# A change to a kernel

A Trainium2 kernel in raw Bass. Each change is traced through the code before it is run; then its result is given, and at the end why.

## The inputs

From the reference program:

~~~python
kernel_name = 'mk_prb_d1_jaxref_r8_18aa20'
~~~

The reference program's inputs, by name, type and shape:

~~~text
L0_attn_x: float32 [2, 1024, 256]
L0_attn_wq_down: float32 [256, 192]
L0_attn_wq_nope: float32 [192, 2048]
L0_attn_wq_rope: float32 [192, 1024]
L0_attn_wkv_down: float32 [256, 64]
L0_attn_wv_up: float32 [64, 3072]
L0_attn_wk_nope: float32 [64, 2048]
L0_attn_wk_rope: float32 [64, 1024]
L0_attn_wo: float32 [3072, 256]
L0_ffn_gate_w: float32 [32, 256]
L0_ffn_w_gate_proj: float32 [32, 96, 256]
L0_ffn_w_up_proj: float32 [32, 96, 256]
L0_ffn_w_down_proj: float32 [32, 256, 96]
~~~

## The kernel

This version passes the check below. Parts that the changes do not touch are left out, as marked.

~~~python
import numpy as np
import concourse.bass as bass
import concourse.mybir as mybir
from contextlib import ExitStack
F32 = mybir.dt.float32
F32R = mybir.dt.float32r
ALU = mybir.AluOpType
ACT = mybir.ActivationFunctionType
AXX, AXXY = mybir.AxisListType.X, mybir.AxisListType.XY
B, T, C = 2, 1024, 256
N = B * T
H, DN, DR = 16, 128, 64
D = DN + DR
QR, KVR = 192, 64
E, I, TOPK = 32, 96, 8
P = 128
NT = N // P
CH = 512
NCH = N // CH
TPC = CH // P
# ... lines 21 to 26 left out
def ge(engine, semaphore, value):
    if not isinstance(value, int) or value > 0:
        engine.wait_ge(semaphore, value)
def tensors(nc, ctx, specs):
    return [ctx.enter_context(nc.sbuf_tensor(name, shape, dt)) for name, shape, dt in specs]
def fold_nope(nc, raw_a, out):
    qn = raw_a[:, 0:512].rearrange("p (e n) -> p e n", e=2)
    kn = raw_a[:, 512:640].rearrange("p (e n) -> p e n", e=2)
    for part in range(2):
        for at, e in ((0, 1), (64, 0)):
            mm = nc.tensor.matmul(out[:, part * P + at:part * P + at + 64], qn[:, e, part * P:(part + 1) * P],
                                  kn[:, e, :], start=True, stop=True)
    return mm
def prepare(nc, d, keep):
    ctx = ExitStack()
    with ctx:
        ident = keep["ident"]
        x, xn, wl, wkg, stats, mv, var, std, rinv, tmp = tensors(nc, ctx, [
            ("x", [P, NT, C], F32), ("xn", [P, NT, C], F32),
            ("wl", [P, 2, 3 * P], F32), ("wkg", [P, 2, KVR + E], F32),
            ("stats", [P, NT, 6], F32), ("mv", [P, NT, 2], F32), ("var", [P, NT], F32), ("std", [P, NT], F32),
            ("rinv", [P, NT], F32), ("rtmp", [P, NT], F32)])
        xT, = tensors(nc, ctx, [("xT", [P, 2, N], F32)])
        ps_t = [[ctx.enter_context(nc.psum_tensor(f"ps_t{h}{k}", [P, CH], F32)) for k in range(2)] for h in range(2)]
        ps_l = [ctx.enter_context(nc.psum_tensor(f"ps_l{k}", [P, CH], F32)) for k in range(3)]
        ps_n = ctx.enter_context(nc.psum_tensor("ps_n", [P, CH], F32))
# ... lines 53 to 59 stand in the diff
        hi_copied, lo_done, ahead_loaded, xT_stored = sem("hi_copied"), sem("lo_done"), sem("ahead_loaded"), sem("xT_stored")
        misc_ready, rope_in, rope_sin, rope_sum, hi_done, latent_lo, rope_lo = (
            keep[n] for n in ("misc_ready", "rope_in", "rope_sin", "rope_sum", "hi_done", "latent_lo", "rope_lo"))
        t1, qhi, qlo, khi = keep["t1"], keep["qhi0"], keep["qlo0"], keep["khi"][0]
        sh = keep["xtf"][:, :, :].rearrange("p k (g c) -> p (k g) c", c=CH)
        first_banks = {"QR0": ps_t[0][1], "KR0": ps_t[1][0], "QL0": ps_t[1][1]}
        block = ctx.enter_context(nc.Block())
        xv = d["x"].rearrange("(n p) c -> p n c", p=P)
        @block.sync
        def _(sp):
            for g in range(NCH):
                sp.dma_start(x[:, g * TPC:(g + 1) * TPC, :], xv[:, g * TPC:(g + 1) * TPC, :]).then_inc(x_loaded[g], 16)
                if g == 0:
                    sp.dma_start(wl[:, :, :], d["wl"]).then_inc(weights_loaded, 16)
                if g == 1:
                    sp.dma_start(wkg[:, :, :], d["wkg"]).then_inc(wkg_loaded, 16)
                if g == 2:
                    sp.dma_start(keep["raw_a"][:, :], d["a"][0]).then_inc(a_first_loaded, 16)
# ... lines 78 to 89 stand in the diff
            def normalise(g):
                tiles = range(g * TPC, (g + 1) * TPC)
                q = slice(g * TPC, (g + 1) * TPC)
                dve.wait_ge(x_loaded[g], 16)
                for t in tiles:
                    nc.vector.bn_stats(stats[:, t, :], x[:, t, :]).then_inc(stats_done, 1)
                dve.wait_ge(stats_done, TPC * (g + 1))
                for t in tiles:
                    nc.vector.bn_aggr(mv[:, t, :], stats[:, t, :]).then_inc(aggregated, 1)
                dve.wait_ge(aggregated, TPC * (g + 1))
                nc.vector.tensor_scalar(var[:, q], mv[:, q, 1], EPS, None, ALU.add).then_inc(norm_step, 1)
# ... lines 101 to 103 left out
                nc.vector.tensor_tensor(tmp[:, q], rinv[:, q], rinv[:, q], ALU.mult).then_inc(norm_step, 1)
                dve.wait_ge(norm_step, 6 * g + 3)
                nc.vector.tensor_tensor(tmp[:, q], tmp[:, q], var[:, q], ALU.mult).then_inc(norm_step, 1)
                dve.wait_ge(norm_step, 6 * g + 4)
                nc.vector.tensor_scalar(tmp[:, q], tmp[:, q], -0.5, 1.5, ALU.mult, ALU.add).then_inc(norm_step, 1)
# ... lines 109 to 129 left out
            def split_first_weights():
                dve.wait_ge(a_first_loaded, 16)
                raw = keep["raw_a"][:, 640:1024]
# ... lines 133 to 138 left out
            def rotate_first():
# ... lines 140 to 144 left out
                for n in range(2):
                    dve.wait_ge(rope_in, 2 * n + 2)
                    nc.vector.tensor_tensor(sh[:, n, :], sh[:, n, :], keep["sinv"][:, 0:CH], ALU.mult).then_inc(rope_sin, 1)
                for n in range(2):
                    dve.wait_ge(rope_sin, n + 1)
                    nc.vector.tensor_tensor(t1[:, n, :], t1[:, n, :], sh[:, n, :], ALU.add).then_inc(rope_sum, 1)
            def first_latent_low():
                ps = first_banks["QL0"]
                dve.wait_ge(hi_done, 2)
                nc.vector.tensor_tensor(qlo[1][0:64, 0:CH], ps[0:64, :], qhi[1][0:64, 0:CH].bitcast(F32), ALU.subtract).then_inc(latent_lo, 1)
                nc.vector.tensor_tensor(qlo[0][64:P, 0:CH], ps[64:P, :], qhi[0][64:P, 0:CH].bitcast(F32), ALU.subtract).then_inc(latent_lo, 1)
# ... lines 156 to 162 left out
            low_parts(2)
            rotate_first()
            first_latent_low()
# ... lines 166 to 173 stand in the diff
                nc.gpsimd.tensor_tensor(qlo[e][rows, 0:CH], t1[rows, 0, :], qhi[e][rows, 0:CH].bitcast(F32), ALU.subtract).then_inc(rope_lo, 1)
            pool.wait_ge(rope_lo, 2)
        @block.scalar
        def _(act):
            act.dma_start(ident[:, :], d["ident"]).then_inc(ident_loaded, 16)
# ... lines 179 to 181 left out
            def take_xT(g):
                act.wait_ge(transposed, 2 * TPC * (g + 1))
                for k in range(2):
                    nc.scalar.activation(xT[:, k, g * CH:(g + 1) * CH], ps_t[g % 2][k][:, :], ACT.Copy).then_inc(xT_ready, 1)
# ... lines 186 to 204 left out
            def first_latent_hi():
                act.wait_ge(misc_ready, 3)
                ps = first_banks["QL0"]
                nc.scalar.activation(qhi[1][0:64, 0:CH], ps[0:64, :], ACT.Copy).then_inc(hi_done, 1)
                nc.scalar.activation(qhi[0][64:P, 0:CH], ps[64:P, :], ACT.Copy).then_inc(hi_done, 1)
            def first_rope_hi(n):
                to = khi if n else qhi
# ... lines 212 to 242 left out
        def _(pe):
# ... lines 244 to 251 left out
            def latents(g):
                s = slice(g * CH, (g + 1) * CH)
                pe.wait_ge(xT_ready, 2 * (g + 1))
                for m, lows in ((2, 3), (0, 4), (1, 5)):
                    ge(pe, lo_done, 5 * (g - 1) + lows if g else 0)
                    ge(pe, hi_copied, 7 * (g - 1) + lows if g else 0)
                    for k in range(2):
                        mm = nc.tensor.matmul(ps_l[m][:, :], wl[:, k, m * P:(m + 1) * P], xT[:, k, s], start=k == 0, stop=k == 1)
                    mm.then_inc(latent_ready, 1)
            def natural(g):
                ge(pe, hi_copied, 7 * g)
                for j in range(TPC):
                    for k in range(2):
                        mm = nc.tensor.matmul(ps_n[:, j * (KVR + E):(j + 1) * (KVR + E)], xT[:, k, (g * TPC + j) * P:(g * TPC + j + 1) * P],
                                              wkg[:, k, :], start=k == 0, stop=k == 1)
                mm.then_inc(natural_ready, 1)
            def project_first():
# ... lines 269 to 273 left out
                for name, passes in (
# ... lines 275 to 277 left out
                    for n, (w, moving) in enumerate(passes):
                        mm = nc.tensor.matmul(first_banks[name][:, :], w, moving, start=n == 0, stop=n == len(passes) - 1)
# ... lines 280 to 291 left out
            fold_nope(nc, keep["raw_a"], ps_t[0][0]).then_inc(folded, 1)
# ... lines 293 to 298 left out
ROUND = 1024
UNITS = ROUND // CH
SLOTS = 3
# ... lines 302 to 307 stand in the diff
        source = d["wT"][bass.ds(turn * TURN_EXPERTS + expert, 1), :].broadcast_to([end - first, ROUND])
        sp.dma_start(to[first:end, :], source).then_inc(loaded, 16)
ROUTED = 16 * 2
TILES = T // P
# ... lines 312 to 315 left out
def misc_order(first=False, last=False):
# ... lines 317 to 365 left out
U = 2 * TILES
# ... lines 367 to 370 left out
def attend(nc, d, keep):
    ctx = ExitStack()
    with ctx:
        khi, klo, kvn = keep["khi"], keep["klo"], keep["kvn"]
        qhi, qlo = ([keep[f"q{w}0"], [ctx.enter_context(nc.sbuf_tensor(f"q{w}1{e}", [P, T], F32R)) for e in range(2)]] for w in ("hi", "lo"))
        cosv, sinv, ident, raw_a, raw_b = (keep[n] for n in ("cosv", "sinv", "ident", "raw_a", "raw_b"))
        causal, rhi, rlo, lhi, llo = (keep[n] for n in ("causal", "rhi", "rlo", "lhi", "llo"))
        rest, shifted, top, total = tensors(nc, ctx, [
            ("rest", [P, NT, E], F32), ("shifted", [P, NT, E], F32), ("top", [P, NT, 8], F32), ("total", [P, NT], F32)])
        logits, w2 = keep["logits"], keep["w2"]
        bhi, blo = tensors(nc, ctx, [("bhi", [P, 256], F32R), ("blo", [P, 256], F32R)])
        sh = keep["xtf"][:, :, :].rearrange("p k (g c) -> p (k g) c", c=CH)
        t1 = keep["t1"]
        rec, on, ohi, olo = tensors(nc, ctx, [
            ("rec", [P, CH], F32), ("on", [P, CH], F32), ("ohi", [P, CH], F32R), ("olo", [P, CH], F32R)])
        wst = t1[0:E, :, :].rearrange("p g c -> p (g c)")
        prob = [[ctx.enter_context(nc.sbuf_tensor(f"prob{par}{e}", [P, (TILES - 1 + par) * P], F32)) for e in range(2)] for par in range(2)]
        pt = [ctx.enter_context(nc.sbuf_tensor(f"pt{par}", [P, 2, TILES - 1 + par, P], F32)) for par in range(2)]
        nm, lsum, linv = tensors(nc, ctx, [("nm", [P, 2], F32), ("lsum", [P, 2, TPC, 2], F32), ("linv", [P, 2, TPC, 2], F32)])
        yacc = keep["yacc"]
        bank = lambda name: ctx.enter_context(nc.psum_tensor(name, [P, CH], F32))
        ps_s = [ctx.enter_context(nc.psum_tensor(f"ps_s{e}", [P, 2, CH], F32)) for e in range(2)]
        ps_t = [bank(f"ps_t{x}") for x in range(2)]
        ps_o, ps_x = bank("ps_o"), bank("ps_x")
        start_banks = {"QR1": ps_s[0][:, 1, :], "KR1": ps_s[1][:, 1, :], "QL1": ps_o}
        def bank_of(b, name):
            if b is None:
                return start_banks[name]
            return ps_s[SPARE[name]][:, 1, :] if name in SPARE else ps_x
        sem = lambda name: ctx.enter_context(nc.semaphore(name))
        a_loaded, b_loaded = sem("a_loaded"), sem("b_loaded")
        route_step, route_exp = sem("route_step"), sem("route_exp")
        scores_ready, max_done, exp_done, pv_done = sem("scores_ready"), sem("max_done"), sem("exp_done"), sem("pv_done")
        turned, copied = [sem(f"turned{x}") for x in range(2)], [sem(f"copied{x}") for x in range(2)]
        misc_ready = keep["misc_ready"]
        a_split, b_split = keep["a_split"], sem("b_split")
        w_rows, w_stored = sem("w_rows"), sem("w_stored")
        rope_in, rope_sin, rope_sum, hi_done, latent_lo, rope_lo = (
            keep[n] for n in ("rope_in", "rope_sin", "rope_sum", "hi_done", "latent_lo", "rope_lo"))
        linv_done, widened, rec_copied, on_done, ohi_done, olo_done, y_added = (sem("linv_done"), sem("widened"), sem("rec_copied"), sem("on_done"),
                                                                       sem("ohi_done"), sem("olo_done"), sem("y_added"))
# ... lines 412 to 462 left out
        def _(pe):
            def side(i, b, name, products):
                held = None if b is None else misc_predecessor(i, b, name)
# ... lines 466 to 471 left out
            def fold_b(i, b):
# ... lines 473 to 475 left out
                def products(out):
                    for e in range(2):
                        for h in range(2):
                            mm = nc.tensor.matmul(out[64 * e:64 * e + 64, 0:C], vt[:, e, h, :], wo[:, e, h, :], start=h == 0, stop=h == 1)
                    return mm
                side(i, b, "B", products)
            def project(i, b, name, p, to_b):
# ... lines 483 to 492 left out
                def products(out):
                    for n, (w, x) in enumerate(passes):
                        mm = nc.tensor.matmul(out[:, :], w, x, start=n == 0, stop=n == len(passes) - 1)
                    return mm
                side(i, b, name, products)
            def scores(i, b, t, e, half):
# ... lines 499 to 508 left out
                if t == TPC and half == 1:
                    held = ("KR1" if e else "QR1") if not is_last(i, b) else "W1" if e else "W3"
# ... lines 511 to 517 left out
                mm = nc.tensor.matmul(out[:, 0:width], qlo[b][e][:, q], khi[b][e][:, kk], start=False, stop=True, skip_group_check=True)
                if diagonal:
                    mm.then_inc(scores_ready, 1)
            def turn(s, t, e, g):
# ... lines 522 to 525 left out
                for at, j in enumerate(groups_of(t)[g]):
                    mm = nc.tensor.transpose(ps_t[x][:, at * P:(at + 1) * P], prob[t % 2][e][:, j * P:(j + 1) * P], ident[:, :])
                mm.then_inc(turned[x], 1)
            def values(s, b, t):
# ... lines 530 to 535 left out
                at = slice(t % TPC * P, (t % TPC + 1) * P)
                for j in range(t + 1):
                    for e in range(2):
                        mm = nc.tensor.matmul(ps_o[64 * e:64 * e + 64, at], kvn[:, b * 8 + j, :], pt[t % 2][:, e, j, :], start=j == 0, stop=j == t)
                        if j == t:
                            mm.then_inc(pv_done, 1)
            def turn_weights(i, b, name):
                g = int(name[1])
                pe.wait_ge(route_step, 2 * NT + 6)
                def products(out):
                    for j in range(TPC):
                        mm = nc.tensor.transpose(out[0:E, j * P:(j + 1) * P], w2[:, g * TPC + j, :], ident[:, :])
                    return mm
                side(i, b, name, products)
            def spread(out):
                for t in range(TPC):
                    mm = nc.tensor.transpose(out[:, t * P:(t + 1) * P], rec[:, t * P:(t + 1) * P], ident[:, :])
                return mm
            def reciprocals(i, b, name, s, c):
# ... lines 555 to 564 stand in the diff
                side(i, b, name, lambda out: out_products(out, m))
            def body(i):
                for b in range(B):
                    s = i * 2 + b
# ... lines 569 to 650 left out
                project(0, None, name, 0, 0)
            pairs_loop(pe, body)
            s, t = 2 * PAIRS - 1, TILES - 1
# ... lines 654 to 665 stand in the diff
        @block.scalar
        def _(act):
            def exponent(s, t, e):
                u = s * U + 2 * t + e
                act.wait_ge(max_done, u + 1)
                before, old = (s, t - 2) if t >= 2 else (s - 1, t + TILES - 2)
                taken = before * TURNS_PER_S + turns_before(old) + 1
                if old >= TPC:
                    ge(act, turned[1], taken + e)
# ... lines 675 to 678 left out
                nc.scalar.activation(prob[t % 2][e][:, 0:len(halves) * width].rearrange("p (h k) -> p h k", k=width),
                                     ps_s[e][:, 0:len(halves), 0:width], ACT.Exp, bias=nm[:, e:e + 1], scale=-1.0,
                                     accum_out=lsum[:, t // TPC, t % TPC, e:e + 1]).then_inc(exp_done, 1)
# ... lines 682 to 697 left out
            def latent_hi(i, b, c, to_b):
                act.wait_ge(misc_ready, misc(i, b, f"QL{c}") + 1)
                ps = bank_of(b, f"QL{c}")
# ... lines 701 to 703 left out
            def rope_hi(s, c, to_b, which=(0, 1)):
                cs = slice(c * CH, (c + 1) * CH)
                for k in which:
                    g, to = 2 * c + k, khi if k else qhi
# ... lines 708 to 710 left out
            def out_hi(s, c, last_y):
# ... lines 712 to 714 left out
                nc.scalar.activation(ohi[:, :], on[:, :], ACT.Copy).then_inc(ohi_done, 1)
            def store_turned(i, b, g):
                act.wait_ge(misc_ready, misc(i, b, f"W{g}") + 1)
                act.wait_ge(rope_lo, 8 * B * PAIRS)
                nc.scalar.activation(wst[:, g * CH:(g + 1) * CH], bank_of(b, f"W{g}")[0:E, :], ACT.Copy).then_inc(w_rows, 1)
            def body(i):
                for b in range(B):
                    s = i * 2 + b
                    earlier = b == 1 or not is_first(i)
                    more = not is_last(i, b)
                    for t in range(TILES):
# ... lines 726 to 729 left out
                        if t == 2 and earlier:
                            last = misc(i, 0, "Y1") if b else misc(i, 0, "QR0") - 1
                            out_hi(s - 1, 1, last)
# ... lines 733 to 738 stand in the diff
                            take_turned(sp, tp, 0, 0)
                        if t == TPC + 1:
                            take_reciprocals(misc(i, b, "L0"), bank_of(b, "L0"))
                        if t == TPC:
                            widen(s, 0)
                        if more and t == TILES - 1:
                            rope_hi(s + 1, 1, 1 - b, (0, 1) if is_last(i) else (0,))
                        if more and t == 2:
# ... lines 747 to 754 left out
                        if more and t in (TPC - 1, TPC):
                            rope_hi(s + 1, 0, 1 - b, (t - TPC + 1,))
                        if earlier and t == 0 and more:
# ... lines 758 to 769 stand in the diff
                            act.wait_ge(route_step, NT + 1)
                            nc.scalar.activation(shifted[:, :, :], shifted[:, :, :], ACT.Exp).then_inc(route_exp, 1)
            latent_hi(0, None, 1, 0)
            pairs_loop(act, body)
            s, t = 2 * PAIRS - 1, TILES - 1
# ... lines 775 to 780 left out
        def _(dve):
            def rope_products(i, b, name, s):
                c = int(name[2])
                g = 2 * c + (name[0] == "K")
                ps = bank_of(b, name)
# ... lines 786 to 789 left out
            def latent_low(i, b, c, s, to_b):
                ps = bank_of(b, f"QL{c}")
# ... lines 792 to 818 left out
            def take_turned(s, t, e, g):
# ... lines 820 to 823 left out
                nc.vector.tensor_copy(pt[t % 2][:, e, blocks[0]:blocks[-1] + 1, :].rearrange("p j q -> p (j q)"),
                                      ps_t[1][:, 0:len(blocks) * P]).then_inc(copied[1], 1)
            def invert(s, c):
                dve.wait_ge(exp_done, s * U + (c + 1) * 2 * TPC)
                ge(dve, rec_copied, s * 2 + c - 1)
                nc.vector.reciprocal(linv[:, c, :, :], lsum[:, c, :, :]).then_inc(linv_done, 1)
            def normalise(s, c):
                dve.wait_ge(rec_copied, s * 2 + c + 1)
                dve.wait_ge(pv_done, 2 * (s * TILES + (c + 1) * TPC))
                ge(dve, olo_done, s * 2 + c)
                nc.vector.tensor_tensor(on[:, :], ps_o[:, :], rec[:, :], ALU.mult).then_inc(on_done, 1)
# ... lines 835 to 842 stand in the diff
                    nc.vector.tensor_tensor(klo[0][e][rows, 0:CH], t1[rows, 1, :], khi[0][e][rows, 0:CH].bitcast(F32),
                                            ALU.subtract).then_inc(rope_lo, 1)
            def body(i):
                for b in range(B):
                    s = i * 2 + b
                    earlier = b == 1 or not is_first(i)
                    more = not is_last(i, b)
                    for t in range(TILES):
# ... lines 851 to 892 left out
                        if t == 1 and earlier:
                            normalise(s - 1, 1)
                        if t == TILES - 1:
# ... lines 896 to 901 stand in the diff
                            route_weights()
            def route_choice(part):
                if part == 0:
                    for t in range(NT):
                        nc.vector.max(top[:, t, :], logits[:, t, :]).then_inc(route_step, 1)
                elif part == 1:
                    dve.wait_ge(route_step, NT)
                    nc.vector.tensor_tensor(shifted[:, :, :], logits[:, :, :], top[:, :, 0:1].broadcast_to([P, NT, E]),
                                            ALU.subtract).then_inc(route_step, 1)
# ... lines 911 to 913 left out
            def route_weights():
                dve.wait_ge(route_step, 2 * NT + 1)
                nc.vector.tensor_tensor(rest[:, :, :], rest[:, :, :], logits[:, :, :], ALU.not_equal).then_inc(route_step, 1)
                dve.wait_ge(route_step, 2 * NT + 2)
                dve.wait_ge(route_exp, 1)
                nc.vector.tensor_tensor(rest[:, :, :], rest[:, :, :], shifted[:, :, :], ALU.mult).then_inc(route_step, 1)
                dve.wait_ge(route_step, 2 * NT + 3)
                nc.vector.tensor_reduce(out=total[:, :], in_=rest[:, :, :], axis=AXX, op=ALU.add).then_inc(route_step, 1)
                dve.wait_ge(route_step, 2 * NT + 4)
                nc.vector.reciprocal(total[:, :], total[:, :]).then_inc(route_step, 1)
                dve.wait_ge(route_step, 2 * NT + 5)
                nc.vector.tensor_tensor(w2[:, :, :], rest[:, :, :], total[:, :].rearrange("p (n o) -> p n o", o=1).broadcast_to([P, NT, E]),
                                        ALU.mult).then_inc(route_step, 1)
# ... lines 927 to 930 left out
                body(i)
            s, t = 2 * PAIRS - 1, TILES - 1
            n = BEFORE_LAST + len(LAST)
# ... lines 934 to 941 stand in the diff
            for m, ps in enumerate((ps_x, ps_t[0])):
                add_out(n + 1 + m, ps, s, 1, 1, m)
        @block.gpsimd
        def _(pool):
            def rope_sum_of(s, g):
                c = g // 2
                pool.wait_ge(rope_in, s * 8 + 2 * g + 2)
                nc.gpsimd.tensor_tensor(sh[:, g, :], sh[:, g, :], sinv[:, c * CH:(c + 1) * CH], ALU.mult).then_inc(rope_sin, 1)
                pool.wait_ge(rope_sin, s * 4 + g + 1)
                nc.gpsimd.tensor_tensor(t1[:, g, :], t1[:, g, :], sh[:, g, :], ALU.add).then_inc(rope_sum, 1)
# ... lines 952 to 967 left out
            def body(i):
                for b in range(B):
                    s = i * 2 + b
                    earlier = b == 1 or not is_first(i)
                    more = not is_last(i, b)
# ... lines 973 to 981 left out
                    else:
                        for k in range(2):
                            pool.wait_ge(keep["x_hi"], k + 1)
                            nc.gpsimd.tensor_tensor(keep["xlo"][k][:, 0:ROUND], keep["xtf"][:, k, :],
                                                    keep["xhi"][k][:, 0:ROUND].bitcast(F32), ALU.subtract).then_inc(keep["x_lo"], 1)
# ... lines 987 to 995 left out
            pairs_loop(pool, body)
def mix(nc, d, keep, out):
    ctx = ExitStack()
# ... lines 999 to 1029 stand in the diff
            with engine.Fori(1, IT // SLOTS) as i:
                body(i)
        @block.sync
        def _(sp):
            for q in range(2, SLOTS):
                sp.dma_start(raw[q], d["e"][q]).then_inc(w_loaded[q], 16)
            for q in range(1, SLOTS):
                load_routing(sp, d, routing[q], q, 0, routing_loaded[q])
            for r in range(ROUNDS):
                def body(i):
                    for q in range(SLOTS):
                        sp.wait_ge(expert_lo, i * SLOTS + (r * IT + q + 1))
                        sp.dma_start(raw[q], d["e"][i * SLOTS + (q + SLOTS)]).then_inc(w_loaded[q], 16)
                        if not isinstance(i, int) or r or q:
                            before = (q - 1) % SLOTS
                            sp.wait_ge(gated, i * (SLOTS * UNITS) + (r * UR + q * UNITS))
                            load_routing(sp, d, routing[before], before, i + (r * (IT // SLOTS) + (q > 0)), routing_loaded[before])
# ... lines 1047 to 1063 stand in the diff
        @block.tensor
        def _(pe):
            def down(r, i, q, c, first):
# ... lines 1067 to 1086 stand in the diff
                    for q in range(SLOTS):
                        for c in range(UNITS):
                            n = i * (SLOTS * UNITS) + (r * UR + q * UNITS + c)
# ... lines 1090 to 1105 stand in the diff
                                down(r, i, q - 1, UNITS - 1, isinstance(i, int) and q == 1)
                            elif not isinstance(i, int):
# ... lines 1108 to 1120 stand in the diff
                act.wait_ge(x_loaded, 16 * (r + 1))
                for k in range(2):
                    nc.scalar.activation(xhi[k][:, r * ROUND:(r + 1) * ROUND], xtf[:, k, :], ACT.Copy).then_inc(x_hi, 1)
            def split_weights(turn, q, n):
                act.wait_ge(w_loaded[q], turn * 16 + 16)
                ge(act, down_done, n * UNITS - UNITS * (SLOTS - 1))
                nc.scalar.activation(whi[q], raw[q], ACT.Copy).then_inc(expert_hi, 1)
            for r in range(ROUNDS):
                def body(i):
                    for q in range(SLOTS):
                        for c in range(UNITS):
# ... lines 1132 to 1138 stand in the diff
                            nc.scalar.activation(hh[:, c, :], hf[:, c, :], ACT.Copy).then_inc(h_hi, 1)
                    if isinstance(i, int) and r + 1 < ROUNDS:
                        split_x(r + 1)
                tiles_loop(act, body)
        @block.vector
        def _(dve):
            def split_x(r):
                for k in range(2):
                    dve.wait_ge(x_hi, 2 * r + k + 1)
                    at = slice(r * ROUND, (r + 1) * ROUND)
                    nc.vector.tensor_tensor(xlo[k][:, at], xtf[:, k, :], xhi[k][:, at].bitcast(F32), ALU.subtract).then_inc(x_lo, 1)
# ... lines 1150 to 1162 stand in the diff
                        for c in range(UNITS):
                            n = i * (SLOTS * UNITS) + (r * UR + q * UNITS + c)
                            dve.wait_ge(silu_done, n + 1)
                            dve.wait_ge(routing_loaded[q], i * ROUTED + (r * (IT // SLOTS) + 1) * ROUTED)
                            nc.vector.tensor_tensor(gs[:, c, :], gs[:, c, :], routing[q][:, c * CH:(c + 1) * CH], ALU.mult).then_inc(gated, 1)
# ... lines 1168 to 1189 stand in the diff
                def body(i):
                    for q in range(SLOTS):
                        for c in range(UNITS):
                            n = i * (SLOTS * UNITS) + (r * UR + q * UNITS + c)
                            pool.wait_ge(h_hi, n + 1)
                            ge(pool, down_done, n - 1)
                            nc.gpsimd.tensor_tensor(hl[:, c, :], hf[:, c, :], hh[:, c, :].bitcast(F32), ALU.subtract).then_inc(h_lo, 1)
                tiles_loop(pool, body)
def build(nc, d, out):
# ... lines 1199 to 1205 stand in the diff
            keep[name] = ctx.enter_context(nc.sbuf_tensor(name, shape, dt))
        keep["xhi"], keep["xlo"] = (keep["q1hi"], keep["q1lo"]), (keep["q2"], keep["kv"])
        keep["routing"] = [keep["sinv"][:, 0:ROUND]]
# ... lines 1209 to 1215 stand in the diff
        with ExitStack() as inner:
            for name, shape, dt in (("kvn", [P, NT, KVR], F32), ("logits", [P, NT, E], F32),
                                    ("causal", [P, T], F32), ("raw_b", [96, 1280], F32),
                                    ("rhi", [P, 384], F32R), ("rlo", [P, 384], F32R), ("lhi", [P, 256], F32R), ("llo", [P, 256], F32R)):
                keep[name] = inner.enter_context(nc.sbuf_tensor(name, shape, dt))
            for w in ("khi", "klo"):
                keep[w] = [[keep["keys0"][:, 2 * (w == "klo") + e, :] for e in range(2)]]
                keep[w] += [[inner.enter_context(nc.sbuf_tensor(f"{w}{b}{e}", [P, T], F32R)) for e in range(2)] for b in range(1, B)]
            keep["a_split"] = inner.enter_context(nc.semaphore("a_split"))
            keep["causal_loaded"] = inner.enter_context(nc.semaphore("causal_loaded"))
            for w in ("qhi", "qlo"):
                keep[w + "0"] = [inner.enter_context(nc.sbuf_tensor(f"{w}0{e}", [P, T], F32R)) for e in range(2)]
            for name in ("misc_ready", "rope_in", "rope_sin", "rope_sum", "hi_done", "latent_lo", "rope_lo"):
                keep[name] = inner.enter_context(nc.semaphore(name))
            prepare(nc, d, keep)
            attend(nc, d, keep)
        mix(nc, d, keep, out)
def laid_out(inputs):
    g = {k: np.asarray(v) for k, v in inputs.items()}
    wqd, wkvd = g["L0_attn_wq_down"], g["L0_attn_wkv_down"]
    wl = np.concatenate([wqd, wqd[:, P:], wkvd, wkvd], axis=1)
    wkg = np.concatenate([wkvd, g["L0_ffn_gate_w"].T], axis=1)
# ... lines 1238 to 1275 left out
def kernel(**inputs):
# ... lines 1277 to 1281 left out
    d["xT"] = nc.dram_tensor("xT_scratch", [P, 2, N], F32, kind="Internal").ap()
# ... lines 1283 to 1287 left out
~~~

## The check

Each version is built for the chip and then run in the instruction-level simulator with its race detector on. The run must end, and the outputs must be finite and agree with the reference within bounds. A version can fail by a data race, a semaphore race, a deadlock, NaN or inf, wrong values, a read of memory that it has not written, or a refusal by the build. The simulator fills memory that was never written with NaN and refuses most reads of bytes that still belong to an earlier tile.

## Change 1, to the kernel above

~~~diff
--- before.py
+++ after.py
@@ -53,7 +53,7 @@
         sem = lambda name: ctx.enter_context(nc.semaphore(name))
         x_loaded = [sem(f"x_loaded{g}") for g in range(NCH)]
         wkg_loaded, a_first_loaded, tables_loaded = sem("wkg_loaded"), sem("a_first_loaded"), sem("tables_loaded")
-        y_zeroed, ident_loaded, folded = sem("y_zeroed"), sem("ident_loaded"), sem("folded")
+        y_loaded, ident_loaded, folded = sem("y_loaded"), sem("ident_loaded"), sem("folded")
         weights_loaded, stats_done, aggregated, norm_step = sem("weights_loaded"), sem("stats_done"), sem("aggregated"), sem("norm_step")
         std_done, normed, transposed, xT_ready = sem("std_done"), sem("normed"), sem("transposed"), sem("xT_ready")
         latent_ready, natural_ready = sem("latent_ready"), sem("natural_ready")
@@ -78,12 +78,14 @@
             for name, to in (("cos", keep["cosv"]), ("sin", keep["sinv"])):
                 sp.dma_start(to[:, :], d[name]).then_inc(tables_loaded, 16)
             sp.dma_start(keep["raw_b"][:, :], d["b"][0]).then_inc(ahead_loaded, 16)
+            sp.dma_start(keep["yacc"][:, :, :], xv).then_inc(y_loaded, 16)
             sp.dma_start(keep["causal"][:, :], d["mask"]).then_inc(keep["causal_loaded"], 16)
             for g in range(NCH):
                 sp.wait_ge(xT_ready, 2 * (g + 1))
                 sp.dma_start(d["xT"][:, :, g * CH:(g + 1) * CH], xT[:, :, g * CH:(g + 1) * CH]).then_inc(xT_stored, 16)
             sp.wait_ge(xT_stored, 16 * NCH)
             sp.wait_ge(ahead_loaded, 16)
+            sp.wait_ge(y_loaded, 16)
             sp.wait_ge(keep["causal_loaded"], 16)
         @block.vector
         def _(dve):
@@ -166,8 +168,6 @@
             low_parts(3)
         @block.gpsimd
         def _(pool):
-            nc.gpsimd.memset(keep["yacc"][:, :, :], 0.0).then_inc(y_zeroed, 1)
-            pool.wait_ge(y_zeroed, 1)
             pool.wait_ge(hi_done, 4)
             for e, rows in ((0, slice(0, 64)), (1, slice(64, P))):
                 ge(pool, rope_lo, e)
@@ -302,6 +302,14 @@
 UP_AT, DOWN_AT, TW = C, 2 * C, 3 * C
 TURN_EXPERTS = SLOTS * P // I
 assert TURN_EXPERTS * I == SLOTS * P and IT % SLOTS == 0
+def gate_or_up(nc, keep, out, q, tokens, w0):
+    whi, wlo, xhi, xlo = keep["whi"][q], keep["wlo"][q], keep["xhi"], keep["xlo"]
+    for k in range(2):
+        cols = slice(w0 + k * P, w0 + (k + 1) * P)
+        nc.tensor.matmul(out[:, :], whi[:, cols], xhi[k][:, tokens], start=k == 0, stop=False)
+        nc.tensor.matmul(out[:, :], whi[:, cols], xlo[k][:, tokens], start=False, stop=False)
+        mm = nc.tensor.matmul(out[:, :], wlo[:, cols], xhi[k][:, tokens], start=False, stop=k == 1)
+    return mm
 def load_routing(sp, d, to, slot, turn, loaded):
     for expert in range(slot * P // I, (slot * P + P - 1) // I + 1):
         first, end = max(0, expert * I - slot * P), min(P, (expert + 1) * I - slot * P)
@@ -555,10 +563,12 @@
                 pe.wait_ge(widened, s * 2 + c + 1)
                 side(i, b, name, spread)
             def out_products(out, m):
-                cols = slice(m * P, (m + 1) * P)
-                nc.tensor.matmul(out[:, :], bhi[:, cols], ohi[:, :], start=True, stop=False)
-                nc.tensor.matmul(out[:, :], bhi[:, cols], olo[:, :], start=False, stop=False)
-                return nc.tensor.matmul(out[:, :], blo[:, cols], ohi[:, :], start=False, stop=True)
+                for h in range(2):
+                    tokens, cols = slice((2 * m + h) * P, (2 * m + h + 1) * P), slice(h * C, (h + 1) * C)
+                    nc.tensor.matmul(out[:, cols], ohi[:, tokens], bhi[:, :], start=True, stop=False)
+                    nc.tensor.matmul(out[:, cols], ohi[:, tokens], blo[:, :], start=False, stop=False)
+                    mm = nc.tensor.matmul(out[:, cols], olo[:, tokens], bhi[:, :], start=False, stop=True)
+                return mm
             def project_out(i, b, name, s, c, m):
                 pe.wait_ge(b_split, i * 2 + 2 if name[1] != "p" or b else i * 2)
                 pe.wait_ge(olo_done, s * 2 + c + 1)
@@ -654,12 +664,19 @@
             for g in range(2):
                 turn(s, t, 0, g)
             values(s, 1, t - 1)
+            pe.wait_ge(keep["x_lo"], 2)
+            pe.wait_ge(keep["expert_lo"], 1)
+            pe.wait_ge(exp_done, s * U + 2 * t + 1)
+            gate_or_up(nc, keep, ps_s[0][:, 0, :], 0, slice(0, CH), 0).then_inc(keep["gate_ready"], 1)
             for g in range(2):
                 turn(s, t, 1, g)
             pe.wait_ge(widened, s * 2 + 2)
             pe.wait_ge(y_added, s * 4 + 2)
             spread(ps_x).then_inc(misc_ready, 1)
+            gate_or_up(nc, keep, ps_s[0][:, 1, :], 0, slice(0, CH), UP_AT).then_inc(keep["up_ready"], 1)
             values(s, 1, t)
+            gate_or_up(nc, keep, ps_s[1][:, 0, :], 0, slice(CH, 2 * CH), 0).then_inc(keep["gate_ready"], 1)
+            gate_or_up(nc, keep, ps_s[1][:, 1, :], 0, slice(CH, 2 * CH), UP_AT).then_inc(keep["up_ready"], 1)
             pe.wait_ge(olo_done, 2 * s + 2)
             for m, out in enumerate((ps_x, ps_t[0])):
                 out_products(out, m).then_inc(misc_ready, 1)
@@ -733,6 +750,8 @@
                         if more and t == TPC + 2:
                             latent_hi(i, b, 1, 1 - b)
                         exponent(s, t, 0)
+                        if not more and t == 3:
+                            store_turned(i, b, t)
                         if t == 1 and earlier:
                             take_reciprocals(misc(i, b, "Lp"), bank_of(b, "Lp"))
                         if has and t == 1:
@@ -758,12 +777,12 @@
                             rope_hi(s, 1, b, (1,))
                         if not earlier and t == 1:
                             rope_hi(0, 1, 0)
-                        if not more and t < 4:
+                        if not more and t < 3:
                             store_turned(i, b, t)
                         if not more and t in (4, 5):
                             act.wait_ge(keep["xT_loaded"], 16)
                             nc.scalar.activation(keep["xhi"][t - 4][:, 0:ROUND], keep["xtf"][:, t - 4, :], ACT.Copy).then_inc(keep["x_hi"], 1)
-                        if not more and t == TILES - 1:
+                        if not more and t == TPC + 2:
                             act.wait_ge(keep["w_loaded"][0], 16)
                             nc.scalar.activation(keep["whi"][0], keep["raw"][0], ACT.Copy).then_inc(keep["expert_hi"], 1)
                         if t == TILES - 1 and is_first(i) and b == 0:
@@ -835,8 +854,9 @@
             def add_out(n, ps, s, b, c, m):
                 dve.wait_ge(misc_ready, n + 1)
                 ge(dve, y_added, s * 4 + 2 * c + m - 4)
-                at = slice(b * T + c * CH, b * T + (c + 1) * CH)
-                nc.vector.tensor_tensor(yacc[:, m, at], yacc[:, m, at], ps[:, :], ALU.add).then_inc(y_added, 1)
+                first = (b * T + c * CH) // P + 2 * m
+                held = yacc[:, first:first + 2, :].rearrange("p t c -> p (t c)")
+                nc.vector.tensor_tensor(held, held, ps[:, :], ALU.add).then_inc(y_added, 1)
             def first_keys_low():
                 for e, rows in ((0, slice(0, 64)), (1, slice(64, P))):
                     dve.wait_ge(hi_done, 6)
@@ -896,6 +916,9 @@
                             add_out(misc(i, b, "Y1"), ps_x, s, b, 0, 1)
                         if not earlier and t == 0:
                             latent_low(0, None, 1, 0, 0)
+                        if not more and t == TILES - 1:
+                            dve.wait_ge(keep["expert_hi"], 1)
+                            nc.vector.tensor_tensor(keep["wlo"][0], keep["raw"][0], keep["whi"][0].bitcast(F32), ALU.subtract).then_inc(keep["expert_lo"], 1)
                         if is_first(i) and b == 0 and t in (5, 6, 7):
                             route_choice(t - 5)
                         if is_first(i) and b == 1 and t == 5:
@@ -934,8 +957,6 @@
             invert(s, 1)
             take_turned(s, t, 0, 1)
             take_turned(s, t, 1, 1)
-            dve.wait_ge(keep["expert_hi"], 1)
-            nc.vector.tensor_tensor(keep["wlo"][0], keep["raw"][0], keep["whi"][0].bitcast(F32), ALU.subtract).then_inc(keep["expert_lo"], 1)
             normalise(s, 1)
             dve.wait_ge(ohi_done, s * 2 + 2)
             nc.vector.tensor_tensor(olo[:, :], on[:, :], ohi[:, :].bitcast(F32), ALU.subtract).then_inc(olo_done, 1)
@@ -999,31 +1020,29 @@
     with ctx:
         yacc, w2, ident = keep["yacc"], keep["w2"], keep["ident"]
         xtf, xhi, xlo = (keep[name] for name in ("xtf", "xhi", "xlo"))
-        raw, whi, wlo, routing = (list(keep[name]) for name in ("raw", "whi", "wlo", "routing"))
+        raw, whi, wlo, routing = (keep[name] for name in ("raw", "whi", "wlo", "routing"))
         for held, name, width, dt in ((raw, "raw", TW, F32), (whi, "whi", TW, F32R), (wlo, "wlo", TW, F32R),
                                       (routing, "routing", ROUND, F32)):
             for q in range(len(held), SLOTS):
                 held.append(ctx.enter_context(nc.sbuf_tensor(f"{name}{q}", [P, width], dt))[:, :])
-        xres, yout = tensors(nc, ctx, [
-            ("xres", [P, NT, C], F32), ("yout", [P, NT, C], F32)])
         gs, hf, hh, hl = tensors(nc, ctx, [
             ("gs", [P, 2, CH], F32), ("hf", [P, 2, CH], F32), ("hh", [P, 2, CH], F32R), ("hl", [P, 2, CH], F32R)])
         bank = lambda name: ctx.enter_context(nc.psum_tensor(name, [P, CH], F32))
-        ps_y = [[bank(f"ps_y{m}{c}") for c in range(UNITS)] for m in range(2)]
-        ps_g, ps_u, ps_t = bank("ps_g"), bank("ps_u"), [bank(f"ps_tr{k}") for k in range(2)]
+        ps_gu = [[bank(f"ps_{name}{c}") for name in ("g", "u")] for c in range(UNITS)]
+        ps_g, ps_u = ([ps_gu[c][k] for c in range(UNITS)] for k in range(2))
+        ps_y = [[bank(f"ps_y{c}{k}") for k in range(2)] for c in range(UNITS)]
         sem = lambda name: ctx.enter_context(nc.semaphore(name))
-        x_loaded, res_loaded, w_loaded = keep["xT_loaded"], sem("res_loaded"), keep["w_loaded"]
+        x_loaded, w_loaded = keep["xT_loaded"], keep["w_loaded"]
         routing_loaded = keep["routing_loaded"]
         x_hi, x_lo, expert_hi, expert_lo = (keep[n] for n in ("x_hi", "x_lo", "expert_hi", "expert_lo"))
         gate_ready, up_ready, silu_done, gated, h_done, h_hi, h_lo, down_done = (
-            sem("gate_ready"), sem("up_ready"), sem("silu_done"), sem("gated"), sem("h_done"),
+            keep["gate_ready"], keep["up_ready"], sem("silu_done"), sem("gated"), sem("h_done"),
             sem("h_hi"), sem("h_lo"), sem("down_done"))
-        y_summed, y_transposed, y_final, stored = sem("y_summed"), sem("y_transposed"), sem("y_final"), sem("stored")
+        y_summed, stored = sem("y_summed"), sem("stored")
         block = ctx.enter_context(nc.Block())
         UR = IT * UNITS
         ROUNDS = N // ROUND
         TR = ROUND // P
-        xv = d["x"].rearrange("(n p) c -> p n c", p=P)
         ov = out.rearrange("(n p) c -> p n c", p=P)
         def tiles_loop(engine, body):
             body(0)
@@ -1047,17 +1066,15 @@
                     if isinstance(i, int) and r + 1 < ROUNDS:
                         sp.wait_ge(x_lo, 2 * (r + 1))
                         sp.dma_start(xtf[:, :, :], d["xT"][:, :, (r + 1) * ROUND:(r + 2) * ROUND]).then_inc(x_loaded, 16)
-                        sp.dma_start(xres[:, :, :], xv).then_inc(res_loaded, 16)
                     if isinstance(i, int) and r:
-                        sp.wait_ge(y_final, r * TR)
-                        sp.dma_start(ov[:, (r - 1) * TR:r * TR, :], yout[:, (r - 1) * TR:r * TR, :]).then_inc(stored, 16)
+                        sp.wait_ge(y_summed, r * 4)
+                        sp.dma_start(ov[:, (r - 1) * TR:r * TR, :], yacc[:, (r - 1) * TR:r * TR, :]).then_inc(stored, 16)
                 tiles_loop(sp, body)
-            at = (ROUNDS - 1) * TR
-            for half in range(2):
-                tiles = slice(at + half * (TR // 2), at + (half + 1) * (TR // 2))
-                sp.wait_ge(y_final, tiles.stop)
-                sp.dma_start(ov[:, tiles, :], yout[:, tiles, :]).then_inc(stored, 16)
-            sp.wait_ge(stored, 16 * (ROUNDS + 1))
+            for part in range(4):
+                at = (ROUNDS - 1) * TR + 2 * part
+                sp.wait_ge(y_summed, (ROUNDS - 1) * 4 + part + 1)
+                sp.dma_start(ov[:, at:at + 2, :], yacc[:, at:at + 2, :]).then_inc(stored, 16)
+            sp.wait_ge(stored, 16 * (ROUNDS + 3))
             for q in range(SLOTS):
                 sp.wait_ge(w_loaded[q], 16 * (1 + ROUNDS * (IT // SLOTS)))
                 sp.wait_ge(routing_loaded[q], ROUTED * ((q < SLOTS - 1) + ROUNDS * (IT // SLOTS)))
@@ -1067,20 +1084,13 @@
                 pe.wait_ge(h_lo, i * (SLOTS * UNITS) + (r * UR + q * UNITS + c + 1))
                 if first:
                     ge(pe, y_summed, (r - 1) * 4 + 2 * c + 2 if r else 0)
-                for m in range(2):
-                    cols = slice(DOWN_AT + m * P, DOWN_AT + (m + 1) * P)
-                    nc.tensor.matmul(ps_y[m][c][:, :], whi[q][:, cols], hh[:, c, :], start=first, stop=False, skip_group_check=True)
-                    nc.tensor.matmul(ps_y[m][c][:, :], whi[q][:, cols], hl[:, c, :], start=False, stop=False, skip_group_check=True)
-                    mm = nc.tensor.matmul(ps_y[m][c][:, :], wlo[q][:, cols], hh[:, c, :], start=False, stop=True, skip_group_check=True)
+                wide = slice(DOWN_AT, DOWN_AT + C)
+                for t in range(TPC):
+                    tokens, to = slice(t * P, (t + 1) * P), ps_y[c][t // 2][:, (t % 2) * C:(t % 2 + 1) * C]
+                    nc.tensor.matmul(to, hh[:, c, tokens], whi[q][:, wide], start=first and t % 2 == 0, stop=False, skip_group_check=True)
+                    nc.tensor.matmul(to, hh[:, c, tokens], wlo[q][:, wide], start=False, stop=False, skip_group_check=True)
+                    mm = nc.tensor.matmul(to, hl[:, c, tokens], whi[q][:, wide], start=False, stop=True, skip_group_check=True)
                 mm.then_inc(down_done, 1)
-            def turn_back(r, c):
-                pe.wait_ge(y_summed, r * 4 + 2 * c + 2)
-                for t in range(c * TPC, (c + 1) * TPC):
-                    ge(pe, y_final, r * TR + t - t % 2 - 2)
-                    for m in range(2):
-                        mm = nc.tensor.transpose(ps_t[t // 2 % 2][:, (t % 2) * C + m * P:(t % 2) * C + (m + 1) * P],
-                                                 yacc[:, m, r * ROUND + t * P:r * ROUND + (t + 1) * P], ident[:, :])
-                    mm.then_inc(y_transposed, 1)
             for r in range(ROUNDS):
                 pe.wait_ge(x_lo, 2 * r + 2)
                 def body(i):
@@ -1090,16 +1100,11 @@
                             tokens = slice((r * UNITS + c) * CH, (r * UNITS + c + 1) * CH)
                             if c == 0:
                                 pe.wait_ge(expert_lo, i * SLOTS + (r * IT + q + 1))
-                            ge(pe, silu_done, n)
-                            for out_ps, w0, done in ((ps_g, 0, gate_ready), (ps_u, UP_AT, up_ready)):
-                                if done is up_ready:
-                                    ge(pe, h_done, n)
-                                for k in range(2):
-                                    cols = slice(w0 + k * P, w0 + (k + 1) * P)
-                                    nc.tensor.matmul(out_ps[:, :], whi[q][:, cols], xhi[k][:, tokens], start=k == 0, stop=False)
-                                    nc.tensor.matmul(out_ps[:, :], whi[q][:, cols], xlo[k][:, tokens], start=False, stop=False)
-                                    mm = nc.tensor.matmul(out_ps[:, :], wlo[q][:, cols], xhi[k][:, tokens], start=False, stop=k == 1)
-                                mm.then_inc(done, 1)
+                            if not (isinstance(i, int) and r == 0 and q == 0):
+                                ge(pe, silu_done, n - 1)
+                                gate_or_up(nc, keep, ps_g[c], q, tokens, 0).then_inc(gate_ready, 1)
+                                ge(pe, h_done, n - 1)
+                                gate_or_up(nc, keep, ps_u[c], q, tokens, UP_AT).then_inc(up_ready, 1)
                             if c:
                                 down(r, i, q, c - 1, isinstance(i, int) and q == 0)
                             elif q:
@@ -1108,13 +1113,8 @@
                                 down(r, i - 1, SLOTS - 1, UNITS - 1, False)
                             elif r:
                                 down(r - 1, IT // SLOTS - 1, SLOTS - 1, UNITS - 1, False)
-                    if isinstance(i, int) and r:
-                        for c in range(UNITS):
-                            turn_back(r - 1, c)
                 tiles_loop(pe, body)
-            turn_back(ROUNDS - 1, 0)
             down(ROUNDS - 1, IT // SLOTS - 1, SLOTS - 1, UNITS - 1, False)
-            turn_back(ROUNDS - 1, 1)
         @block.scalar
         def _(act):
             def split_x(r):
@@ -1132,7 +1132,7 @@
                             n = i * (SLOTS * UNITS) + (r * UR + q * UNITS + c)
                             act.wait_ge(gate_ready, n + 1)
                             ge(act, h_done, n - 1)
-                            nc.scalar.activation(gs[:, c, :], ps_g[:, :], ACT.Silu).then_inc(silu_done, 1)
+                            nc.scalar.activation(gs[:, c, :], ps_g[c][:, :], ACT.Silu).then_inc(silu_done, 1)
                             if c == 0:
                                 split_weights(i + (r * (IT // SLOTS) + (q == SLOTS - 1)), (q + 1) % SLOTS, i * SLOTS + (r * IT + q + 1))
                             act.wait_ge(h_done, n + 1)
@@ -1150,13 +1150,12 @@
             def split_weights(q, n):
                 dve.wait_ge(expert_hi, n + 1)
                 nc.vector.tensor_tensor(wlo[q], raw[q], whi[q].bitcast(F32), ALU.subtract).then_inc(expert_lo, 1)
-            def add_residual(r, c):
-                dve.wait_ge(res_loaded, 16)
-                for t in range(c * TPC, (c + 1) * TPC, 2):
-                    dve.wait_ge(y_transposed, r * TR + t + 2)
-                    for h in range(2):
-                        n = r * TR + t + h
-                        nc.vector.tensor_tensor(yout[:, n, :], xres[:, n, :], ps_t[t // 2 % 2][:, h * C:(h + 1) * C], ALU.add).then_inc(y_final, 1)
+            def take_sums(r, c):
+                dve.wait_ge(down_done, (r + 1) * UR - (UNITS - 1 - c))
+                for k in range(2):
+                    at = r * TR + c * TPC + 2 * k
+                    held = yacc[:, at:at + 2, :].rearrange("p t c -> p (t c)")
+                    nc.vector.tensor_tensor(held, held, ps_y[c][k][:, :], ALU.add).then_inc(y_summed, 1)
             for r in range(ROUNDS):
                 def body(i):
                     for q in range(SLOTS):
@@ -1168,22 +1167,17 @@
                             dve.wait_ge(gated, n + 1)
                             dve.wait_ge(up_ready, n + 1)
                             ge(dve, h_lo, n - 1)
-                            nc.vector.tensor_tensor(hf[:, c, :], gs[:, c, :], ps_u[:, :], ALU.mult).then_inc(h_done, 1)
+                            nc.vector.tensor_tensor(hf[:, c, :], gs[:, c, :], ps_u[c][:, :], ALU.mult).then_inc(h_done, 1)
                             if c == 0:
                                 split_weights((q + 1) % SLOTS, i * SLOTS + (r * IT + q + 1))
+                            if isinstance(i, int) and r and q == 0 and c == 0:
+                                take_sums(r - 1, UNITS - 1)
                     if isinstance(i, int) and r + 1 < ROUNDS:
                         split_x(r + 1)
-                    if isinstance(i, int) and r:
-                        for c in range(UNITS):
-                            add_residual(r - 1, c)
                 tiles_loop(dve, body)
-                for c in range(UNITS):
-                    dve.wait_ge(down_done, (r + 1) * UR - (UNITS - 1 - c))
-                    for m in range(2):
-                        at = slice(r * ROUND + c * CH, r * ROUND + (c + 1) * CH)
-                        nc.vector.tensor_tensor(yacc[:, m, at], yacc[:, m, at], ps_y[m][c][:, :], ALU.add).then_inc(y_summed, 1)
-                    if r == ROUNDS - 1:
-                        add_residual(r, c)
+                take_sums(r, 0)
+                if r == ROUNDS - 1:
+                    take_sums(r, UNITS - 1)
         @block.gpsimd
         def _(pool):
             for r in range(ROUNDS):
@@ -1199,7 +1193,7 @@
     ctx = ExitStack()
     with ctx:
         keep = {}
-        for name, shape, dt in (("ident", [P, P], F32), ("w2", [P, NT, E], F32), ("yacc", [P, 2, N], F32),
+        for name, shape, dt in (("ident", [P, P], F32), ("w2", [P, NT, E], F32), ("yacc", [P, NT, C], F32),
                                 ("q1hi", [P, N], F32R), ("q1lo", [P, N], F32R), ("q2", [P, N], F32R), ("kv", [P, N], F32R),
                                 ("keys0", [P, 4, T], F32R), ("t1", [P, 4, CH], F32), ("xtf", [P, 2, ROUND], F32),
                                 ("cosv", [P, T], F32), ("sinv", [P, T], F32), ("raw_a", [P, 1024], F32)):
@@ -1209,7 +1203,7 @@
         keep["raw"] = [keep[name][:, 0:TW] for name in ("raw_a", "cosv")]
         keep["whi"], keep["wlo"] = [keep["keys0"][:, 2, 0:TW]], [keep["keys0"][:, 3, 0:TW]]
         assert T >= TW and T >= ROUND
-        for name in ("xT_loaded", "x_hi", "x_lo", "expert_hi", "expert_lo"):
+        for name in ("xT_loaded", "x_hi", "x_lo", "expert_hi", "expert_lo", "gate_ready", "up_ready"):
             keep[name] = ctx.enter_context(nc.semaphore(name))
         keep["routing_loaded"] = [ctx.enter_context(nc.semaphore(f"routing_loaded{q}")) for q in range(SLOTS)]
         keep["w_loaded"] = [ctx.enter_context(nc.semaphore(f"w_loaded{q}")) for q in range(SLOTS)]
~~~

### Trace

1. Hunks in order.
- Prepare: `y_zeroed` becomes `y_loaded`. SP loads `yacc` from `xv` and waits for it. The Pool memset and its wait go.
- New `gate_or_up`: six matmuls into one bank.
- `out_products`: tokens are now stationary, two 256-column halves.
- PE tail: four early `gate_or_up` calls into `ps_s`, with waits on `x_lo`, `expert_lo`, `exp_done`.
- ACT: `store_turned` 3 moves up; the `whi[0]` split moves from t=7 to t=6.
- DVE: `add_out` indexes [P,NT,C]; the `wlo[0]` split moves from the tail into t=7.
- Mix: lists shared, `xres`/`yout` gone, banks renamed, `gate_ready`/`up_ready` kept. Stores come from `yacc`, `down` is token-major, `turn_back` goes, `take_sums` replaces `add_residual`.
- Build: `yacc` [P,16,256], two new kept semaphores.

2. `yacc` initial value. `sp.dma_start(keep["yacc"][:, :, :], xv)` has shapes [128,16,256] on both sides. The only other writer in prepare was the removed memset. `sp.wait_ge(y_loaded, 16)` closes the block before `add_out` runs. The removed `y_zeroed` wait protected nothing else. Residual x is therefore in `yacc` once, and `xres` is no longer added.

3. `out_products`. For m=1, h=0: tokens 256:384 of `ohi`, contraction over 128 latent rows, moving `bhi` [128,256], output columns 0:256. Result is [token, C], which is the old product transposed. Does h=1's `start=True` damage h=0 in the same bank? By the Trainium skill's PSUM page it clears bits, not data, over the bank; h=0 has already issued its three products, and matmuls complete in order, so nothing accumulates there later. The hi·hi, hi·lo, lo·hi terms are all present. Operands are F32R in SBUF and 256 columns fit.

4. `add_out`. For b=1,c=1,m=1: first=(1024+512)/128+2=14, tiles 14 and 15. PSUM columns 0:256 hold token tile 2m, 256:512 tile 2m+1, matching `"p t c -> p (t c)"`. Waits on `misc_ready` and `y_added` are unchanged.

5. Early gate in bank `ps_s[0][:, 0, :]`. Who still reads it? Last t=7 scores for e=0 are read by the max and then by `exponent(s,7,0)`, which reads both halves. `exp_done >= s*U + 2*t + 1` means e=0 is done: s*16 earlier exponents, 14 for t<7, then e=0. Both halves are free, so the up write to `ps_s[0][:, 1, :]` is also covered. W3's use of that bank was before the t=4 scores.

6. `ps_s[1]` writes come after `values(s, 1, t)`. Those values consume `pt` for e=1, which comes from `turn(s,t,1,g)` of `prob[1][1]`, written by `exponent(s,7,1)`. The waits of `turn` and `values` are in omitted lines, but they order data those functions need in the passing code; DVE's `take_turned(s, t, 1, 1)` feeds it.

7. Operands of the early gate. `xhi` is written by ACT at t=4,5, `xlo` by Pool with `x_lo`; PE waits for 2, and Pool waited for `x_hi`. `whi[0]` is `keys0[:, 2]`, i.e. `klo[0][0]`, and `wlo[0]` is `klo[0][1]`. In the last half b=1 no score reads `klo[0]`. ACT at t=6 has waited for max of b=1 scores, later in PE order than b=0's. PE waits `expert_lo` 1, whose producer waited `expert_hi` 1. Tokens 0:512 lie in `0:ROUND`.

8. Does DVE's new t=7 wait form a cycle? It waits for ACT's t=6 copy, which waits `w_loaded[0]` and earlier exponents. PE's `expert_lo` wait follows `values(s,1,6)`. Nothing printed in ACT's t=6 needs that PE tail. The issue point of the `raw_a` load is omitted; no finding can rest on it.

9. `store_turned` 3 now stands between `exponent(s,3,0)` and whatever follows. It waits for W3 in `misc_ready`. Could PE's W3 itself need `exponent(s,3,1)`? The PE body is left out. Printed dependencies of W3 are `route_step` and its bank's predecessor; the later scores (t=4, e=0, half 1) wait for W3 to leave. Storing it earlier relaxes that, and a cycle needs an unseen PE order. It remains a residual risk.

10. Do mix banks match the early results? Attend allocates `ps_s0` (two banks), then `ps_s1` (two). Mix allocates g0,u0,g1,u1. So g0=`ps_s[0][:,0]`, u0=`ps_s[0][:,1]`, g1=`ps_s[1][:,0]`, u1=`ps_s[1][:,1]`, given that the context exits free the banks in the same way. The gates use c=0 tokens 0:512 and c=1 tokens 512:1024, the order gate, up, gate, up. Counters enter mix at 2 and 2, and ACT's `gate_ready >= n+1` passes for n=0,1. PE skips exactly i=0,r=0,q=0, both c.

11. Steady state. n=2: PE waits `silu_done` 1, so bank g0 was read at n=0; up waits `h_done` 1. n=3 waits 2. In round 1, n=UR waits UR-1, which frees bank c=0. ACT and DVE read only banks with completed increments, so no bank conflict appears. `gate_or_up` reads `keep["whi"][q]` for q=1,2: the `list(...)` copies are removed, so `held.append` fills those same lists.

12. `down`. t=0: start on the first expert clears the bank; t=1 starts with `False`. Its columns have clear bits, so its first product overwrites and the next two add. Later experts all add. t=2,3 do the same in `ps_y[c][1]`. The c=1 flag is true at q=1,i=0, which is the first call for c=1. Fine.

13. Round change. End of r=0: `take_sums(0,0)` waits `down_done` UR-1, y_summed 2. Round 1, n=UR: PE issues gate, up, then `down(0, ..., c=1)`, reaching UR. DVE after h of n=UR waits UR and adds, y_summed 4. PE's first `down` c=0 waits 2; c=1 at q=1 waits 4. No cycle: PE's last old down needs only `h_lo` UR. ACT's split waits come before it in the old way.

14. Stores. Round 1 body waits 4 and stores tiles 0:8. Tail parts 0..3 wait 5..8 and store tiles 8:10 to 14:16, matching `take_sums(1,0)` and `(1,1)`. Stored total is 1+4=5=ROUNDS+3. Removed `y_final` waits guarded only removed buffers.

15. Space falls by 32 KiB per partition in mix; attend does not grow. One semaphore renamed and two moved to outer scope.

16. Weighing: every printed count closes. Riskiest new access is the early gate write into `ps_s[0]`, closed by `pe.wait_ge(exp_done, s * U + 2 * t + 1)`. The unseen place of W3 on PE is what could still deadlock. The forecast is a pass.

Verdict before the run: it passes the check (chance of passing: 79 in 100).

### Result

The version read memory that it had not written, or went out of bounds.

~~~text
RuntimeError: Attempt to read data for psum tensor ps_g0 (id: 15) accessed memory that's potentially conflicting with
  - ps_s0 (line 400, 
~~~

## Trying a fix

The message names the PSUM tensor `ps_g0` (id 15) as the one read and `ps_s0`, made at line 400, as a holder of the bytes; the rest is cut. The new tail of `attend` writes the first gate through `ps_s[0][:, 0, :]`. The changed `mix` allocates four new banks in `ps_gu` and skips `gate_or_up` for `r == 0 and q == 0`, so `Silu` at n=0 reads `ps_g0` before any write through it. Step 10 matched addresses, but an equal address does not hand over ownership. The same slip covers `ps_u0`, `ps_g1` and `ps_u1`. Producer and consumer need one live tensor. It cannot be made before `prepare`, whose 4+3+1 tensors fill all eight banks; between `prepare` and `attend`, on the outer `ctx`, it fits and outlives both.

~~~diff
--- before.py
+++ after.py
@@ -398,5 +398,5 @@
         yacc = keep["yacc"]
         bank = lambda name: ctx.enter_context(nc.psum_tensor(name, [P, CH], F32))
-        ps_s = [ctx.enter_context(nc.psum_tensor(f"ps_s{e}", [P, 2, CH], F32)) for e in range(2)]
+        ps_s = keep["ps_s"]
         ps_t = [bank(f"ps_t{x}") for x in range(2)]
         ps_o, ps_x = bank("ps_o"), bank("ps_x")
@@ -1029,6 +1029,5 @@
             ("gs", [P, 2, CH], F32), ("hf", [P, 2, CH], F32), ("hh", [P, 2, CH], F32R), ("hl", [P, 2, CH], F32R)])
         bank = lambda name: ctx.enter_context(nc.psum_tensor(name, [P, CH], F32))
-        ps_gu = [[bank(f"ps_{name}{c}") for name in ("g", "u")] for c in range(UNITS)]
-        ps_g, ps_u = ([ps_gu[c][k] for c in range(UNITS)] for k in range(2))
+        ps_g, ps_u = ([keep["ps_s"][c][:, k, :] for c in range(UNITS)] for k in range(2))
         ps_y = [[bank(f"ps_y{c}{k}") for k in range(2)] for c in range(UNITS)]
         sem = lambda name: ctx.enter_context(nc.semaphore(name))
@@ -1223,4 +1222,5 @@
                 keep[name] = inner.enter_context(nc.semaphore(name))
             prepare(nc, d, keep)
+            keep["ps_s"] = [ctx.enter_context(nc.psum_tensor(f"ps_s{e}", [P, 2, CH], F32)) for e in range(2)]
             attend(nc, d, keep)
         mix(nc, d, keep, out)
~~~

All four early results are now read through the tensors that were written, still allocated when `mix` starts. `attend` keeps 4+2+2 banks and `mix` holds 4+4, so both reach exactly eight. Semaphore counts do not move. Releasing the inner stack while `ps_s` lives should be harmless, since that stack holds no PSUM tensor. The remaining risk is a later fault in the rewritten `down`, `take_sums` or stores, whose printed counts close. A pass is expected. Chance of passing: 85 in 100.

The patched version passed the check.

The run confirms that the refused read is gone and that no further fault follows in the simulator; the patched version was not run on a chip. If the old banks lined up as step 10 lists them, the accesses are unchanged and the patch only quiets the check, while making the shared placement certain instead of assumed. No order is added, and the early gate and up products stay. The skip also asks for `isinstance(i, int)`, so `gate_or_up` is left out only in the first pass, `body(0)`.

## Why change 1 failed

The deciding rule is the check's own: most reads of bytes that still belong to an earlier tile are refused, and this one was. Before change 1, PE wrote the gate and up banks inside `mix`, with `start=k == 0`, the gate ahead of each Silu and the up ahead of each multiply that reads it, so writer and reader always used the same tensors.

A chip knows no tensor names, and the Trainium skill's PSUM page states that PSUM data persist within a process because nothing resets them. If all four banks line up as step 10 lists them, the values are the intended ones and only the checker objects (not run).

The trace in hindsight. Step 10 went wrong. It met the exact place, writing "g0=`ps_s[0][:,0]`, u0=`ps_s[0][:,1]`", and tested only whether the addresses agree, "given that the context exits free the banks in the same way". It assumed that equal addresses make the data readable under a new name.

The printed lines were enough to see it: `ps_s` is entered in `attend`'s `ctx`, `ps_gu` in `mix`'s, and PE's first gate write in `mix`, at n=2, waits for `silu_done` 1. Asking who writes the first gate bank under its `mix` name before the first Silu gives the answer: nobody.

Step 16 then ranked the early write into `ps_s[0]` as the riskiest access and closed it with `exp_done`, which orders the write but says nothing of the later read. The possible deadlock from the moved `store_turned`, left open in step 9, did not occur in the simulator: the patched version keeps that move and passes. The counts of steps 11, 13 and 14 hold.

To carry over. When a change lets one phase produce data in SBUF or PSUM that a later phase reads, this check needs, for most reads, both to use the same allocated tensor and not merely the same bytes. For each skipped first write, name who writes that tensor, under that name, before its first read.
